# A change to a kernel

A Trainium2 kernel in raw Bass. Each change is traced through the code before it is run; then its result is given, and at the end why.

## The inputs

From the reference program:

~~~python
kernel_name = 'mk_perceiver_d2_seqx_r4_e2bc2f'
~~~

The reference program's inputs, by name, type and shape:

~~~text
x: float32 [1, 256, 512]
ctx_512: float32 [1, 4096, 128]
L0_xattn_Wq: float32 [512, 512]
L0_xattn_Wkv_expand: float32 [1024, 128]
L0_xattn_Wout: float32 [512, 512]
L0_attn_Wq: float32 [512, 1024]
L0_attn_Wk: float32 [512, 2048]
L0_attn_Wv: float32 [512, 2048]
L0_attn_Wb: float32 [512, 16]
L0_attn_Wa: float32 [512, 8]
L0_attn_A_log: float32 [8]
L0_attn_dt_bias: float32 [8]
L0_attn_conv_q_w: float32 [1024, 1, 4]
L0_attn_conv_k_w: float32 [2048, 1, 4]
L0_attn_conv_v_w: float32 [2048, 1, 4]
L0_attn_Wg: float32 [512, 1024]
L0_attn_norm_w: float32 [128]
L0_attn_Wo: float32 [1024, 512]
L0_ffn_gate_w: float32 [64, 512]
L0_ffn_w13: float32 [64, 512, 512]
L0_ffn_w2: float32 [64, 512, 256]
L1_xattn_Wq: float32 [2048, 512]
L1_xattn_w_kc_q: float32 [16, 128, 384]
L1_xattn_w_kc_kv: float32 [16, 128, 128]
L1_xattn_W_qr: float32 [16, 384, 64]
L1_xattn_W_kr: float32 [16, 128, 64]
L1_xattn_Wo: float32 [512, 2048]
L1_attn_mask: int32 [2, 1, 512]
L1_attn_in_proj_w: float32 [8512, 512]
L1_attn_conv_w: float32 [4352, 1, 4]
L1_attn_conv_b: float32 [4352]
L1_attn_A_log: float32 [64]
L1_attn_dt_bias: float32 [64]
L1_attn_D: float32 [64]
L1_attn_norm_w: float32 [4096]
L1_attn_out_proj_w: float32 [512, 4096]
L1_ffn_gate_w: float32 [8, 512]
L1_ffn_w1: float32 [8, 512, 1024]
L1_ffn_w2: float32 [8, 1024, 512]
L1_ffn_w3: float32 [8, 512, 1024]
~~~

## The kernel

This version passes the check below. Parts that the changes do not touch are left out, as marked.

~~~python
from contextlib import ExitStack
import numpy as np
import concourse.bass as bass
from concourse import mybir
F32 = mybir.dt.float32
F32R = mybir.dt.float32r
ACT = mybir.ActivationFunctionType
ALU = mybir.AluOpType
AX_X = mybir.AxisListType.X
P = 128
TOK = 256
TT = TOK // P
D = 512
KT = D // P
# ... lines 15 to 47 left out
class Chain:
    def __init__(self, eng, sem):
        self.eng, self.sem, self.n = eng, sem, 0
# ... lines 51 to 54 left out
    def wait(self):
        self.eng.wait_ge(self.sem, self.n)
    def wait_before_last(self):
        self.eng.wait_ge(self.sem, self.n - 1)
# ... lines 59 to 62 left out
def open_env(nc, ctx, io):
    e = Env()
    e.nc, e.io = nc, io
    def sb(name, shape):
        return ctx.enter_context(nc.sbuf_tensor("sb_" + name, shape, F32))
    e.ps = ctx.enter_context(nc.psum_tensor("banks", [P, 8, 512], F32))
    e.fixed = sb("fixed", [P, C_N])
    e.small = sb("small", [P, S_N])
    e.xres = sb("xres", [P, TT, D])
    e.xnbuf = sb("xnbuf", [P, 2 * TT * D])
    e.xn = e.xnbuf[:, 0:TT * D].rearrange("p (t d) -> p t d", t=TT)
    e.xnT = e.xnbuf[:, TT * D:2 * TT * D].rearrange("p (k t) -> p k t", k=KT)
# ... lines 75 to 83 left out
    e.w_used = ctx.enter_context(nc.semaphore("w_used"))
    e.boot = ctx.enter_context(nc.semaphore("boot"))
    e.n0 = 0
# ... lines 87 to 89 left out
def layer_sems(nc, ctx, tag, names):
    return {n: ctx.enter_context(nc.semaphore(f"{tag}_{n}")) for n in names}
# ... lines 92 to 106 left out
def stream(sp, e, first, count):
    lo = first + RING if first or e.preloaded else 0
    hi = min(first + count + RING, e.slots)
# ... lines 110 to 116 left out
    if turns > 1:
        with sp.Fori(0, turns) as i:
            for u in range(RING):
                sp.wait_ge(e.w_used, i * RING + (lo + u - RING + 1))
# ... lines 121 to 126 left out
def load_slot(sp, e, n, u):
    sp.wait_ge(e.w_used, n - RING + 1)
    sp.dma_start(e.ring[:, u, :], e.io["wall"][n]).then_inc(e.w_in[u], 16)
def slot_in(eng, e, n):
    eng.wait_ge(e.w_in[n % RING], 16 * (n // RING + 1))
    return e.ring[:, n % RING, :]
def ln_vector(dve, e, s):
# ... lines 134 to 142 left out
    for t in range(TT):
        dve.tensor_scalar(e.xn[:, t, :], e.xres[:, t, :], e.mv[:, t, 0:1], e.std[:, t:t + 1],
                          ALU.subtract, ALU.mult).then_inc(s["ln_xn"], 1)
    dve.wait_ge(s["ln_turned"], 1)
    dve.tensor_copy(e.xnT[:, 0:2, :], e.ps[:, 0, :].rearrange("p (k t) -> p k t", k=2)).then_inc(s["ln_done"], 1)
def ln_scalar(act, e, s):
# ... lines 149 to 151 left out
    act.activation(e.xnT[:, 2:4, :], e.ps[:, 1, :].rearrange("p (k t) -> p k t", k=2), ACT.Copy)\
# ... lines 153 to 165 left out
def open_split(sb, scope):
    return [sb(n, [P, 4, KT, P], F32R, scope) for n in ("w_hi", "w_lo")] + \
        [sb(n, [P, KT, TOK], F32R, scope) for n in ("x_hi", "x_lo")]
def tile_of(w, i):
    return w.rearrange("p (k n) -> p k n", k=KT)[:, :, (i % 6) * P:(i % 6 + 1) * P]
def split_x_hi(act, e, s, x_hi):
    act.wait_ge(s["ln_done"], 2)
    act.activation(x_hi[:, :, :], e.xnT[:, :, :], ACT.Copy).then_inc(s["x_hi"], 1)
def split_x_lo(dve, e, s, x_hi, x_lo):
    dve.wait_ge(s["x_hi"], 1)
    dve.tensor_tensor(x_lo[:, :, :], e.xnT[:, :, :], x_hi[:, :, :].bitcast(F32), ALU.subtract).then_inc(s["x_lo"], 1)
def split_w_hi(act, e, s, i, w_hi):
    w = slot_in(act, e, e.n0 + i // 6)
    if i >= 4:
        act.wait_ge(s["tile_mm"], i - 3)
    act.activation(w_hi[:, i % 4, :, :], tile_of(w, i), ACT.Copy).then_inc(s["w_hi"], 1)
def split_w_lo(pool, e, s, i, w_hi, w_lo):
    w = slot_in(pool, e, e.n0 + i // 6)
    pool.wait_ge(s["w_hi"], i + 1)
    pool.tensor_tensor(w_lo[:, i % 4, :, :], tile_of(w, i), w_hi[:, i % 4, :, :].bitcast(F32), ALU.subtract)\
        .then_inc(s["w_lo"], 1)
def project_tile(pe, e, s, i, split):
    w_hi, w_lo, x_hi, x_lo = split
# ... lines 189 to 193 left out
    for k in range(KT):
        out = e.ps[:, i % 4, 0:TOK]
        last = pe.matmul(out, w_hi[:, i % 4, k, :], x_hi[:, k, :], start=(k == 0), stop=False)
        if k == 0 and i and i % 6 == 0:
            last.then_inc(e.w_used, 1)
        pe.matmul(out, w_hi[:, i % 4, k, :], x_lo[:, k, :], start=False, stop=False)
        last = pe.matmul(out, w_lo[:, i % 4, k, :], x_hi[:, k, :], start=False, stop=(k == KT - 1))
# ... lines 201 to 203 left out
def tap_scalar(act, s, i, conv, bank, tap):
    if i >= CR:
        act.wait_ge(s["silu"], i - CR + 1)
    act.activation(conv, bank, ACT.Copy, scale=tap).then_inc(s["tap"], 1)
# ... lines 208 to 228 left out
def layer_l0x(e, first_layer=True):
    nc, ps, fixed = e.nc, e.ps, e.fixed
    NH, HD = 16, 32
    G = 4
    SCALE = float(np.float32(1.0) / np.sqrt(np.float32(HD)))
    n0 = e.n0
    with ExitStack() as ctx:
        def sb(name, shape):
            return ctx.enter_context(nc.sbuf_tensor("l0x_" + name, shape, F32))
        s = layer_sems(nc, ctx, "l0x", LN_SEMS + [
            "k_mm", "v_mm", "q_mm", "kqv", "score_mm", "masked", "top", "prob", "turn_mm", "turned", "o_mm",
            "o_sb", "oT_mm", "oT_sb", "out_mm", "dve_self"])
        ctxT = sb("ctxT", [P, TOK])
        kT = sb("kT", [P, 4, TOK])
        v = sb("v", [P, TT, D])
# ... lines 244 to 248 left out
        o = sb("o", [P, TT, D])
        oT = sb("oT", [P, KT, TOK])
        causal = fixed[:, C_CAUSAL:C_CAUSAL + 2 * P]
        with nc.Block(no_gpsimd_drain=True) as block:
            @block.sync
            def _(sp):
# ... lines 255 to 258 left out
                stream(sp, e, n0, N_L0X)
            @block.tensor
            def _(pe):
                pe.wait_ge(e.boot, 64)
                w = slot_in(pe, e, n0)
# ... lines 264 to 272 left out
                for m in range(4):
                    for k in range(KT):
                        last = pe.matmul(ps[:, 6 + m // 2, (m % 2) * TOK:(m % 2 + 1) * TOK],
                                         w[:, k * D + m * P:k * D + (m + 1) * P], e.xnT[:, k, :],
# ... lines 277 to 279 left out
                pe.nop().then_inc(e.w_used, 1)
                for g in range(4):
                    r = slice(32 * g, 32 * g + 32)
# ... lines 283 to 297 left out
                    last.then_inc(s["turn_mm"], 1)
                    pe.wait_ge(s["turned"], 2 * (g + 1))
                    for m in range(G):
                        h = 4 * m + g
                        hs = slice(HD * h, HD * (h + 1))
# ... lines 303 to 313 left out
                w = slot_in(pe, e, n0 + 1)
                for t in range(TT):
                    for k in range(KT):
                        last = pe.matmul(ps[:, 2 + t, :], oT[:, k, t * P:(t + 1) * P], w[:, k * D:(k + 1) * D],
                                         start=(k == 0), stop=(k == KT - 1))
                    last.then_inc(s["out_mm"], 1)
                pe.wait_ge(s["out_mm"], TT)
                pe.nop().then_inc(e.w_used, 1)
            @block.scalar
            def _(act):
# ... lines 324 to 326 left out
                act.activation(v[:, :, :], ps[:, 4:6, :], ACT.Copy).then_inc(s["kqv"], 1)
                act.wait_ge(s["q_mm"], 1)
                act.activation(qT[:, :, :].rearrange("p a b -> p (a b)"),
                               ps[:, 6:8, :].rearrange("p a b -> p (a b)"), ACT.Copy).then_inc(s["kqv"], 1)
                for g in range(4):
# ... lines 332 to 339 left out
                    act.wait_ge(s["turn_mm"], g + 1)
                    act.activation(pT[:, :, :, :].rearrange("p a b c -> p (a b c)")[:, 1024:1536],
                                   ps[:, 5, :], ACT.Copy)\
                        .then_inc(s["turned"], 1)
            @block.vector
            def _(dve):
# ... lines 346 to 351 left out
                for g in range(4):
                    dve.wait_ge(s["score_mm"], g + 1)
                    if g:
                        dve.wait_ge(s["turn_mm"], g)
# ... lines 356 to 368 left out
                    dve.wait_ge(s["turn_mm"], g + 1)
# ... lines 370 to 383 left out
                for t in range(TT):
                    dve.wait_ge(s["out_mm"], t + 1)
                    me.did(dve.tensor_tensor(e.xres[:, t, :], e.xres[:, t, :], ps[:, 2 + t, :], ALU.add))
        clear_sems(nc, s)
    e.n0 += N_L0X
def layer_moe(e, tag, n_experts, parts, top_k, router_at):
    nc, ps = e.nc, e.ps
    n0 = e.n0
# ... lines 392 to 394 left out
    INNER = 256
    W2 = KT * 2 * INNER
    NV = max(n_experts, 8) + (8 - top_k)
    with ExitStack() as ctx:
        def sb(name, shape, dt=F32):
            return ctx.enter_context(nc.sbuf_tensor(f"{tag}_{name}", shape, dt))
# ... lines 401 to 413 left out
        w2_hi, w2_lo = sb("w2_hi", [P, 2, 2 * D], F32R), sb("w2_lo", [P, 2, 2 * D], F32R)
# ... lines 415 to 426 left out
        def first_hi(act, at):
            b, slot = at[1] % 2, (n0 + at[1]) % RING
            act.wait_ge(e.w_in[slot], at[0] * 16 + 16 * ((n0 + at[1]) // RING + 1))
            if not early(at, 2):
                act.wait_ge(s["first_mm"], count(at, 2, -2))
            act.activation(w1_hi[:, b, :], e.ring[:, slot, 0:W2], ACT.Copy).then_inc(s["w1_hi"], 1)
        def first_lo(dve, at):
            b, slot = at[1] % 2, (n0 + at[1]) % RING
            dve.wait_ge(s["w1_hi"], count(at, 1, 1))
            dve.tensor_tensor(w1_lo[:, b, :], e.ring[:, slot, 0:W2], w1_hi[:, b, :].bitcast(F32), ALU.subtract)\
                .then_inc(s["w1_lo"], 1)
        def second_hi(act, at):
            b, slot = at[1] % 2, (n0 + at[1]) % RING
            if not early(at, 2):
                act.wait_ge(s["second_mm"], count(at, 2, -2))
            act.activation(w2_hi[:, b, :], e.ring[:, slot, W2:SLOT], ACT.Copy).then_inc(s["w2_hi"], 1)
        def second_lo(dve, at):
            b, slot = at[1] % 2, (n0 + at[1]) % RING
            dve.wait_ge(s["w2_hi"], count(at, 1, 1))
            dve.tensor_tensor(w2_lo[:, b, :], e.ring[:, slot, W2:SLOT], w2_hi[:, b, :].bitcast(F32), ALU.subtract)\
                .then_inc(e.w_used, 1)
        def first_half(pe, at):
# ... lines 449 to 452 left out
            for f in range(4):
                out = ps[:, 2 * b + f // 2, (f % 2) * TOK:(f % 2 + 1) * TOK]
                for k in range(KT):
                    w = slice(k * 2 * INNER + f * P, k * 2 * INNER + (f + 1) * P)
# ... lines 457 to 461 left out
        def second_half(pe, at):
            b = at[1] % 2
            pe.wait_ge(s["h_lo"], count(at, 1, 1))
            pe.wait_ge(e.w_used, count(at, 1, n0 + 1))
            if not early(at, 2):
                pe.wait_ge(s["added"], count(at, 2, -2))
            for t in range(TT):
                out, tok = ps[:, 4 + 2 * b + t, :], slice(t * P, (t + 1) * P)
                for k in range(2):
                    w = slice(k * D, (k + 1) * D)
# ... lines 472 to 488 left out
        def inner_hi(act, at):
# ... lines 490 to 493 left out
            act.activation(h_hi[:, b, :, :].rearrange("p k t -> p (k t)"), h[:, b, :], ACT.Copy)\
                .then_inc(s["h_hi"], 1)
        def inner_lo(dve, at):
            b = at[1] % 2
            dve.wait_ge(s["h_hi"], count(at, 1, 1))
            dve.tensor_tensor(h_lo[:, b, :, :].rearrange("p k t -> p (k t)"), h[:, b, :],
                              h_hi[:, b, :, :].rearrange("p k t -> p (k t)").bitcast(F32), ALU.subtract)\
# ... lines 501 to 536 left out
        def all_steps(eng, step):
            for u in range(RING):
                step(eng, (0, u))
            with eng.Fori(1, TURNS - 1) as i:
                for u in range(RING):
                    step(eng, (i, u))
            for u in range(RING):
                step(eng, (TURNS - 1, u))
        with nc.Block(no_gpsimd_drain=True) as block:
            @block.sync
            def _(sp):
                if tag == "l0f":
                    rope_sync(sp, e)
                stream(sp, e, n0, steps)
# ... lines 551 to 568 left out
            def _(act):
# ... lines 570 to 573 left out
                act.activation(x_hi[:, :, :], e.xnT, ACT.Copy).then_inc(s["x_hi"], 1)
# ... lines 575 to 585 left out
            def _(dve):
# ... lines 587 to 591 left out
                dve.tensor_tensor(x_lo[:, :, :], e.xnT, x_hi[:, :, :].bitcast(F32), ALU.subtract)\
# ... lines 593 to 623 left out
                me.did(dve.tensor_tensor(comb[:, :, :], prob[:, :, 0:n_experts], left[:, :, 0:n_experts],
                                         ALU.subtract))
# ... lines 626 to 632 left out
    e.n0 += steps
# ... lines 634 to 666 left out
def layer_l0a(e):
    nc, ps = e.nc, e.ps
    n0 = e.n0
# ... lines 670 to 676 left out
    with ExitStack() as ctx:
        def sb(name, shape, dt=F32, scope=ctx):
            return scope.enter_context(nc.sbuf_tensor("l0a_" + name, shape, dt))
        s = layer_sems(nc, ctx, "l0a", LN_SEMS + SPLIT_SEMS + [
# ... lines 681 to 686 left out
            "sq", "ss_mm", "rms", "rinv", "rb_mm", "gated", "y", "out_mm"])
        big = {i: sb(f"big{i}", [P, 4096]) for i in (0, 1, 3, 4, 5)}
        mid = {i: sb(f"mid{i}", [P, 2048]) for i in (0, 3)}
        with ExitStack() as scope:
            split = open_split(sb, scope)
# ... lines 692 to 723 left out
        S = big[1][:, 2048:4096].rearrange("p (b h d) -> p b h d", b=2, h=NH)
        sq = big[3][:, 0:2048].rearrange("p (h t) -> p h t", h=NH)
        yT = big[3][:, 2048:4096].rearrange("p (h t) -> p h t", h=NH)
# ... lines 727 to 743 left out
        with nc.Block(no_gpsimd_drain=True) as block:
            @block.sync
            def _(sp):
                stream(sp, e, n0, N_L0A)
            @block.tensor
            def _(pe):
# ... lines 750 to 773 left out
                for i in range(TILES):
# ... lines 775 to 778 left out
                    project_tile(pe, e, s, i, split)
                pe.wait_ge(s["silu"], TILES)
                pe.nop().then_inc(e.w_used, 1)
# ... lines 782 to 831 left out
                for h in range(NH):
                    if h >= 2:
                        pe.wait_ge(s["g_sb"], h - 1)
                    for c in range(NC):
                        at = slice(c * P, (c + 1) * P)
# ... lines 837 to 870 left out
                def level_xy(n):
# ... lines 872 to 879 left out
                    for c in range(NC):
                        at = slice(c * P, (c + 1) * P)
# ... lines 882 to 893 left out
                for c in range(NC):
                    at = slice(c * P, (c + 1) * P)
# ... lines 896 to 936 left out
                for t in range(TT):
                    for h in range(NH):
                        w = slot_in(pe, e, n0 + 8 + h // 4)
                        last = pe.matmul(ps[:, 6 + t, :], yT[:, h, t * P:(t + 1) * P],
                                         w[:, (h % 4) * D:(h % 4 + 1) * D], start=(h == 0), stop=(h == NH - 1))
                    last.then_inc(s["out_mm"], 1)
                pe.wait_ge(s["out_mm"], TT)
                for _ in range(2):
                    pe.nop().then_inc(e.w_used, 1)
            @block.scalar
            def _(act):
                me = Chain(act, s["act_self"])
                ln_scalar(act, e, s)
                split_x_hi(act, e, s, split[2])
                for i in range(AHEAD):
                    split_w_hi(act, e, s, i, split[0])
# ... lines 953 to 961 left out
                me.did(act.activation(r_negA, r_negA, ACT.Copy, scale=-1.0))
# ... lines 963 to 965 left out
                for i in range(CONV_TILES):
                    if i + AHEAD < TILES:
                        split_w_hi(act, e, s, i + AHEAD, split[0])
# ... lines 969 to 973 left out
                    act.activation(pad[:, i % CR, 3:3 + TOK], ps[:, i % 4, 0:TOK], ACT.Copy).then_inc(s["tile_ev"], 1)
# ... lines 975 to 982 left out
                for i in range(CONV_TILES, TILES):
                    if i + AHEAD < TILES:
                        split_w_hi(act, e, s, i + AHEAD, split[0])
# ... lines 986 to 988 left out
                    if i == CONV_TILES:
                        act.wait_ge(s["cols_mm"], 1)
                        act.activation(cols[:, 0:112], ps[:, 5, 0:112], ACT.Copy).then_inc(s["cols"], 1)
# ... lines 992 to 994 left out
                def squared(n, bank):
# ... lines 996 to 999 left out
                for h in range(NH):
                    act.wait_ge(s["kt_mm"], h + 1)
                    squared(n, ps[:, h % 2, :])
                    n += 1
                    act.activation(ktm[:, h, :, :].rearrange("p c d -> p (c d)"), ps[:, h % 2, :], ACT.Copy)\
                        .then_inc(s["kt_sb"], 1)
                    if h % 2 == 0:
                        act.wait_ge(s["qt_mm"], h // 2 + 1)
                        squared(n, ps[:, 2 + h // 2 % 2, :])
                        n += 1
                        act.activation(qtm[:, h:h + 2, :, :].rearrange("p h t d -> p (h t d)"),
                                       ps[:, 2 + h // 2 % 2, :], ACT.Copy).then_inc(s["qt_sb"], 1)
# ... lines 1012 to 1014 left out
                for m in range(2 * NC):
                    c, x = divmod(m, 2)
                    act.wait_ge(s["kn_mm"], m + 1)
                    act.activation(keyT[:, 4 * x:4 * x + 4, c * P:(c + 1) * P],
                                   ps[:, x, :].rearrange("p (h r) -> p h r", h=4), ACT.Copy).then_inc(s["kn_sb"], 1)
                for j in range(4):
                    act.wait_ge(s["qn_mm"], j + 1)
                    act.activation(QT[:, 2 * j:2 * j + 2, :].rearrange("p h t -> p (h t)"), ps[:, 2 + j % 2, :],
                                   ACT.Copy).then_inc(s["qn_sb"], 1)
                act.wait_ge(s["scan"], NH)
                for c in range(NC):
                    act.wait_ge(s["kb_mm"], 2 * c + 2)
                    act.activation(KbT[:, 4:8, c * P:(c + 1) * P], ps[:, 5, :].rearrange("p (h r) -> p h r", h=4),
                                   ACT.Copy).then_inc(s["kb_a"], 1)
                for j in range(4):
                    act.wait_ge(s["qc_mm"], j + 1)
                    act.activation(QcT[:, 2 * j:2 * j + 2, :].rearrange("p h t -> p (h t)"), ps[:, j % 2, :],
                                   ACT.Copy).then_inc(s["qc_sb"], 1)
                for n in range(NH, NH * LEVELS):
# ... lines 1034 to 1036 left out
                    act.activation(Y[:, n % 2, :, :].rearrange("p c d -> p (c d)"), ps[:, n % 2, :], ACT.Copy)\
                        .then_inc(s["y_sb"], 1)
                for c in range(NC):
                    for x in range(2):
# ... lines 1041 to 1043 left out
                        act.activation(U[:, 4 * x:4 * x + 4, :].rearrange("p h d -> p (h d)"), ps[:, 2 + x, :],
                                       ACT.Copy).then_inc(s["u_sb"], 1)
                    act.wait_ge(s["o_mm"], c + 1)
                    act.activation(OT[:, :, c * CTOK:(c + 1) * CTOK],
                                   ps[:, 6 + c % 2, :].rearrange("p (h t) -> p h t", h=NH), ACT.Copy)\
# ... lines 1049 to 1056 left out
            def _(pool):
                for i in range(TILES):
                    split_w_lo(pool, e, s, i, *split[0:2])
# ... lines 1060 to 1074 left out
                for c in range(1, NC - 1):
                    for x in range(2):
# ... lines 1077 to 1079 left out
                        hh = slice(4 * x, 4 * x + 4)
# ... lines 1081 to 1083 left out
            def _(dve):
                me = Chain(dve, s["dve_self"])
                ln_vector(dve, e, s)
                split_x_lo(dve, e, s, split[2], split[3])
# ... lines 1088 to 1101 left out
                def rows_end():
# ... lines 1103 to 1106 left out
                    for c in range(NC):
                        at = slice(c * P, (c + 1) * P)
# ... lines 1109 to 1192 left out
                for n in range(NH * LEVELS):
                    l, h = divmod(n, NH)
                    x, xt = (v[:, h, :, :].rearrange("p c d -> p (c d)") for v in (X, XT))
                    if l == 0:
                        dve.wait_ge(s["y_mm"], n + 1)
                        dve.tensor_tensor(x, ident4, ps[:, n % 2, :], ALU.subtract).then_inc(s["x_up"], 1)
                        dve.wait_ge(s["g_mm"], NH)
                        dve.tensor_tensor(xt, ident4, CTm[:, n % 2, :, :].rearrange("p c d -> p (c d)"),
                                          ALU.subtract).then_inc(s["xt_up"], 1)
# ... lines 1202 to 1206 left out
                    if l < LEVELS - 1:
                        dve.wait_ge(s["x_up"], n - NH + 1)
                        dve.tensor_tensor(x, x, ps[:, 2 + n % 2, :], ALU.subtract).then_inc(s["x_up"], 1)
                    dve.tensor_tensor(xt, xt, ps[:, 4 + n % 2, :], ALU.subtract).then_inc(s["xt_up"], 1)
                dve.wait_ge(s["ct"], NH * LEVELS)
                for c in range(NC):
                    for x in range(2):
                        hh = slice(4 * x, 4 * x + 4)
# ... lines 1215 to 1225 left out
                    for x in range(2):
                        hh = slice(4 * x, 4 * x + 4)
# ... lines 1228 to 1237 left out
                dve.scalar_tensor_tensor(out=yT[:, :, :], in0=OT[:, :, :], scalar=small[:, S_ANORM:S_ANORM + 1],
# ... lines 1239 to 1243 left out
                flat = yT[:, :, :].rearrange("p h t -> p (h t)")
                dve.tensor_tensor(flat, flat, ps[:, 2:6, :].rearrange("p a n -> p (a n)"), ALU.mult)\
                    .then_inc(s["y"], 1)
                for t in range(TT):
                    dve.wait_ge(s["out_mm"], t + 1)
                    me.did(dve.tensor_tensor(e.xres[:, t, :], e.xres[:, t, :], ps[:, 6 + t, :], ALU.add))
        clear_sems(nc, s)
    e.n0 += N_L0A
# ... lines 1252 to 1258 left out
def open_rope(e, ctx):
    nc = e.nc
    def sb(name, shape):
        return ctx.enter_context(nc.sbuf_tensor("rope_" + name, shape, F32))
# ... lines 1263 to 1290 left out
def layer_l1x(e):
    nc, ps = e.nc, e.ps
    n0 = e.n0
# ... lines 1294 to 1297 left out
    PAIRS = NH // 2
    with ExitStack() as ctx:
        def sb(name, shape, dt=F32, scope=ctx):
            return scope.enter_context(nc.sbuf_tensor("l1x_" + name, shape, dt))
        s = layer_sems(nc, ctx, "l1x", LN_SEMS + [
            "dve_self", "tables", "kvT_mm", "kvT_hi", "kvT_lo", "kv_hi", "kv_lo", "q_mm", "q_sb", "big_mm", "big_d", "rotated", "qr_mm", "qr_sb",
            "q2_mm", "q2_sb", "cur_in", "cur", "score_mm", "tops", "top", "exp", "turn_mm", "p_hi", "p_lo", "ctx_mm",
            "taken", "take", "rescale", "cT_mm", "cT_sb", "lat_mm", "lat_sb", "out_mm"])
        kvT_hi, kvT_lo = sb("kvT_hi", [P, CTX], F32R), sb("kvT_lo", [P, CTX], F32R)
        kv = sb("kv", [P, CT, 2, P], F32R)
        with ExitStack() as scope:
            rope_q = sb("rope_q", [P, 2, 3, TOK], scope=scope)
            q1 = sb("q1", [P, 2, TOK], scope=scope)
            rc = sb("rc", [P, 3, TOK], scope=scope)
            qr = sb("qr", [64, 2, TOK], scope=scope)
# ... lines 1313 to 1330 left out
        def all_steps(eng, step):
# ... lines 1332 to 1334 left out
            with eng.Fori(1, PAIRS) as i:
# ... lines 1336 to 1338 left out
            last = PAIRS - 1
# ... lines 1340 to 1343 left out
        with nc.Block(no_gpsimd_drain=True) as block:
            @block.sync
            def _(sp):
                sp.dma_start(rope_q[:, :, :, :].rearrange("p a b c -> p (a b c)"), e.io["rope_q"])\
                    .then_inc(s["tables"], 16)
                stream(sp, e, n0, N_L1X)
            @block.tensor
            def _(pe):
# ... lines 1352 to 1361 left out
                def q_of(h):
                    w = head(slot_in(pe, e, n0 + h // 2), h)
                    if h >= 2:
                        pe.wait_ge(s["q_sb"], h - 1)
                    for k in range(KT):
                        last = pe.matmul(ps[:, h % 2, 0:TOK], w[:, L1X_WQ + k * P:L1X_WQ + (k + 1) * P],
                                         e.xnT[:, k, :], start=(k == 0), stop=(k == KT - 1))
                        if k == 0 and used[0]:
                            last.then_inc(e.w_used, 1)
                            used[0] = False
                    last.then_inc(s["q_mm"], 1)
                def big_of(h):
                    w = head(e.ring[:, (n0 + h // 2) % RING, :], h)
# ... lines 1375 to 1382 left out
                def qr_of(h):
                    w = head(e.ring[:, (n0 + h // 2) % RING, :], h)
# ... lines 1385 to 1391 left out
                def q2_of(h):
                    w = head(e.ring[:, (n0 + h // 2) % RING, :], h)
# ... lines 1394 to 1400 left out
                for h in range(NH + 3):
# ... lines 1402 to 1407 left out
                    if h >= 3:
                        if used[0]:
                            pe.wait_ge(s["q2_mm"], h - 3)
                            pe.nop().then_inc(e.w_used, 1)
# ... lines 1412 to 1414 left out
                pe.nop().then_inc(e.w_used, 1)
                pe.wait_ge(s["q2_sb"], NH)
                def score(at, b):
# ... lines 1418 to 1424 left out
                    out, q = ps[:, b, :], slice(qt * P, (qt + 1) * P)
                    k = slice(half * 2048 + b * 512, half * 2048 + (b + 1) * 512)
# ... lines 1427 to 1430 left out
                def turn_group(at, q):
# ... lines 1432 to 1440 left out
                    last.then_inc(s["turn_mm"], 1)
# ... lines 1442 to 1487 left out
                def latent(j):
                    w = slot_in(pe, e, n0 + PAIRS + j // 2)
# ... lines 1490 to 1492 left out
                    for x in range(2):
                        h = 2 * j + x
                        at = 4 * D + (h % 4) * P
# ... lines 1496 to 1498 left out
                def project(j):
                    pe.wait_ge(s["lat_sb"], j + 1)
                    w = slot_in(pe, e, n0 + PAIRS + j // 2)
                    for x in range(2):
                        h = 2 * j + x
                        for t in range(TT):
                            last = pe.matmul(ps[:, 6 + t, :], cx[:, h, t * P:(t + 1) * P],
                                             w[:, (h % 4) * D:(h % 4 + 1) * D], start=(h == 0), stop=(h == NH - 1))
                            if j % 2 == 0 and x == 0 and t == 0 and j:
                                last.then_inc(e.w_used, 1)
                    if j == PAIRS - 1:
                        last.then_inc(s["out_mm"], 1)
                pe.wait_ge(s["take"], TAKE * 4 * PAIRS)
                for j in range(PAIRS + 2):
                    if j < PAIRS:
                        turn_pair(j)
                    if 1 <= j <= PAIRS:
# ... lines 1516 to 1518 left out
                pe.wait_ge(s["out_mm"], 1)
                pe.nop().then_inc(e.w_used, 1)
            @block.scalar
            def _(act):
                for g in range(CT // 4):
                    act.wait_ge(s["kvT_mm"], g + 1)
                    act.activation(kvT_hi[:, g * 512:(g + 1) * 512], ps[:, 2 + g % 6, :], ACT.Copy)\
                        .then_inc(s["kvT_hi"], 1)
                ln_scalar(act, e, s)
                for h in range(NH + 3):
                    if h == 4:
                        act.activation(kv[:, :, 0, :], e.kvr[:, :, :], ACT.Copy).then_inc(s["kv_hi"], 1)
                    if h < NH:
# ... lines 1532 to 1534 left out
                        act.activation(q1[:, h % 2, :], ps[:, h % 2, 0:TOK], ACT.Copy).then_inc(s["q_sb"], 1)
                    if 2 <= h <= NH + 1:
# ... lines 1537 to 1540 left out
                        act.activation(qr[:, x % 2, :], ps[0:64, 4 + x % 2, 0:TOK], ACT.Copy)\
                            .then_inc(s["qr_sb"], 1)
                    if h >= 3:
                        x = h - 3
                        act.wait_ge(s["q2_mm"], x + 1)
                        act.activation(q2T[:, x, :], ps[:, 6 + x % 2, 0:TOK], ACT.Copy).then_inc(s["q2_sb"], 1)
                def hi(at, q):
                    turn, u = at
                    n = (turn * SUBS + u) * 4 + q
                    act.wait_ge(s["turn_mm"], n + 1)
                    if not (isinstance(turn, int) and n < 4):
                        act.wait_ge(s["ctx_mm"], n - 3)
                    act.activation(pT_hi[:, q, :, :].rearrange("p a b -> p (a b)"), ps[:, 4 + q % 2, :], ACT.Copy)\
# ... lines 1554 to 1579 left out
                for j in range(PAIRS):
                    act.wait_ge(s["lat_mm"], j + 1)
                    act.activation(cx[:, 2 * j:2 * j + 2, :].rearrange("p a b -> p (a b)"), ps[:, 2 + j % 2, :],
                                   ACT.Copy).then_inc(s["lat_sb"], 1)
            @block.gpsimd
            def _(pool):
# ... lines 1586 to 1588 left out
                def rest(x):
                    pool.tensor_tensor(cur_lo[:, x, :], cur[:, x, :], cur_hi[:, x, :].bitcast(F32), ALU.subtract)\
# ... lines 1591 to 1596 left out
                with pool.Fori(1, PAIRS) as i:
# ... lines 1598 to 1604 left out
            def _(dve):
                me = Chain(dve, s["dve_self"])
                for g in range(CT // 4):
                    dve.wait_ge(s["kvT_hi"], g + 1)
                    dve.tensor_tensor(kvT_lo[:, g * 512:(g + 1) * 512], ps[:, 2 + g % 6, :],
                                      kvT_hi[:, g * 512:(g + 1) * 512].bitcast(F32), ALU.subtract)\
# ... lines 1611 to 1613 left out
                for h in range(NH):
                    if h == 4:
                        dve.wait_ge(s["kv_hi"], 1)
                        dve.tensor_tensor(kv[:, :, 1, :], e.kvr[:, :, :], kv[:, :, 0, :].bitcast(F32), ALU.subtract)\
# ... lines 1618 to 1656 left out
                def lo(at, q):
                    n = (at[0] * SUBS + at[1]) * 4 + q
                    dve.wait_ge(s["p_hi"], n + 1)
                    dve.tensor_tensor(pT_lo[:, q, :, :].rearrange("p a b -> p (a b)"), ps[:, 4 + q % 2, :],
                                      pT_hi[:, q, :, :].rearrange("p a b -> p (a b)").bitcast(F32), ALU.subtract)\
# ... lines 1662 to 1724 left out
                dve.wait_ge(s["take"], TAKE * 4 * PAIRS)
                for j in range(PAIRS):
                    dve.wait_ge(s["cT_mm"], j + 1)
                    if j >= 2:
                        dve.wait_ge(s["lat_mm"], j - 1)
                    dve.tensor_copy(ccT[:, j % 2, 0:2, :].rearrange("p a b -> p (a b)"), ps[:, j % 2, :])\
                        .then_inc(s["cT_sb"], 1)
                dve.wait_ge(s["out_mm"], 1)
                for t in range(TT):
                    dve.tensor_tensor(e.xres[:, t, :], e.xres[:, t, :], ps[:, 6 + t, :], ALU.add)\
                        .then_inc(s["cT_sb"], 1)
        clear_sems(nc, s)
    e.n0 += N_L1X
def layer_l1a(e):
    nc, ps = e.nc, e.ps
    n0 = e.n0
    NH, HD = 64, 64
    INNER = NH * HD
    F = INNER // P
    CONV_TILES = 2 + F
    ROWS_MIDDLE, ROWS_END = (8, 14, 20), 28
    GROUPS = 8
    GH = NH // GROUPS
    PAIRS = NH // 2
    with ExitStack() as ctx:
        def sb(name, shape, dt=F32, scope=ctx):
            return scope.enter_context(nc.sbuf_tensor("l1a_" + name, shape, dt))
        s = layer_sems(nc, ctx, "l1a", LN_SEMS + SPLIT_SEMS + [
            "tap",
# ... lines 1754 to 1760 stand in the diff
        Bt = sb("Bt", [P, P])
        GT = sb("GT", [P, TT, P])
        L = sb("L", [P, 2, 2, TT, P])
        M = sb("M", [P, 2, 2, TT, P])
        st = sb("st", [P, 512])
        sg = sb("sg", [P, TT, 512])
        y = sb("y", [P, TT, 512])
        dtm = sb("dtm", [P, 3, NH])
# ... lines 1769 to 1777 stand in the diff
        conv = flat[:, 1536:1536 + CR * TOK].rearrange("p (b n) -> p b n", b=CR)
        xf = flat[:, 3072:3072 + 4 * TOK].rearrange("p (b n) -> p b n", b=4)
        r_x, r_a, r_y, r_z, r_e = (flat[0:64, 4096 + i * TOK:4096 + (i + 1) * TOK] for i in range(5))
        r_0 = flat[0:64, 5376:5504]
        r_c = flat[0:64, 5504:5632]
# ... lines 1783 to 1788 stand in the diff
        def squares(act, g, me):
            for c in range(TT):
                act.wait_ge(s["y"], 2 * g + c + 1)
                if 2 * g + c:
                    act.wait_ge(s["squared"], 2 * g + c)
                act.activation(junk[:, :], y[:, c, :], ACT.Square, accum_out=ssq[:, c, g:g + 1])\
                    .then_inc(s["squared"], 1)
        with nc.Block(no_gpsimd_drain=True) as block:
            @block.sync
            def _(sp):
                stream(sp, e, n0, N_L1A)
            @block.tensor
            def _(pe):
                ln_tensor(pe, e, s)
                for k in range(KT):
                    last = pe.matmul(ps[0:64, 4, 0:TOK], small[:, S_MDT + 64 * k:S_MDT + 64 * k + 64], e.xnT[:, k, :],
                                     start=(k == 0), stop=(k == KT - 1))
                last.then_inc(s["dt_mm"], 1)
                def turn_x(j):
                    pe.wait_ge(s["silu"], 2 * j + 4)
                    if j >= 2:
                        pe.wait_ge(s["xt_sb"], j - 1)
                    for t in range(TT):
                        for x in range(2):
                            last = pe.transpose(ps[:, 6 + j % 2, t * 256 + x * P:t * 256 + (x + 1) * P],
                                                xf[:, (2 * j + x) % 4, t * P:(t + 1) * P], ident)
                    last.then_inc(s["xt_mm"], 1)
                for i in range(CONV_TILES):
                    project_tile(pe, e, s, i, split)
                    if i >= 8 and i % 2 == 0:
                        turn_x((i - 8) // 2)
                for j in range((CONV_TILES - 8) // 2, F // 2):
                    turn_x(j)
                pe.nop().then_inc(e.w_used, 1)
                for c in range(TT):
                    at = slice(c * P, (c + 1) * P)
# ... lines 1825 to 1841 left out
                def diagonal(q):
                    g = q // 4
                    pe.wait_ge(s["m"], q + 1)
                    if q % 4 == 0:
                        pe.wait_ge(s["xdt"], 2 * g + 2)
                        if g:
                            pe.wait_ge(s["diag_read"], 2 * g)
                    for x in range(2):
                        h = 2 * q + x
                        for c in range(TT):
                            last = pe.matmul(ps[:, 2 + c, (h % GH) * HD:(h % GH + 1) * HD], M[:, q % 2, x, c, :],
                                             xdt[:, c, h * HD:(h + 1) * HD], start=True, stop=True)
                    last.then_inc(s["diag_mm"], 1)
                def gates(g, c):
                    w = slot_in(pe, e, n0 + 6 + g)
# ... lines 1857 to 1859 left out
                    for k in range(KT):
                        last = pe.matmul(ps[:, 5, :], e.xnT[:, k, c * P:(c + 1) * P], w[:, k * 512:(k + 1) * 512],
                                         start=(k == 0), stop=(k == KT - 1))
                        if k == 0 and c == 0 and g:
                            last.then_inc(e.w_used, 1)
                    last.then_inc(s["gate_mm"], 1)
                def state(g):
                    pe.wait_ge(s["xs"], g + 1)
                    if g:
                        pe.wait_ge(s["off_read"], g)
                    pe.matmul(ps[:, 4, :], Bt[:, :], xsg[:, g % 2, :], start=True, stop=True).then_inc(s["st_mm"], 1)
                def off(g):
                    pe.wait_ge(s["st_sb"], g + 1)
                    pe.matmul(ps[:, 4, :], BC[:, 1, P:TOK], st[:, :], start=True, stop=True).then_inc(s["off_mm"], 1)
                def turn_y(g):
                    for c in range(TT):
                        pe.wait_ge(s["y"], 2 * g + c + 1)
                        if g:
                            pe.wait_ge(s["yT"], 2 * g + c - 1)
                        for j in range(4):
                            last = pe.transpose(ps[:, 6 + c, j * P:(j + 1) * P], y[:, c, j * P:(j + 1) * P], ident)
                        last.then_inc(s["turn_mm"], 1)
                decays(0)
                decays(1)
                for g in range(GROUPS):
                    gates(g, 0)
                    for q in range(4 * g, 4 * g + 4):
                        diagonal(q)
                        if q + 2 < PAIRS:
                            decays(q + 2)
                        if q == 4 * g + 1 and g:
                            turn_y(g - 1)
                    gates(g, 1)
# ... lines 1893 to 1908 stand in the diff
                me = Chain(act, s["act_self"])
                ln_scalar(act, e, s)
                split_x_hi(act, e, s, split[2])
                for i in range(AHEAD):
                    split_w_hi(act, e, s, i, split[0])
                def silu(i):
                    act.wait_ge(s["conv"], i + 1)
                    if i >= 6:
                        act.wait_ge(s["xt_mm"], (i - 4) // 2)
                    out = BC[:, i, :] if i < 2 else xf[:, (i - 2) % 4, :]
                    act.activation(out, conv[:, i % CR, :], ACT.Silu, bias=small[:, S_MBIAS + i:S_MBIAS + i + 1])\
                        .then_inc(s["silu"], 1)
                def turned_x(j):
                    act.wait_ge(s["xt_mm"], j + 1)
                    act.activation(xh[:, :, j * 256:(j + 1) * 256], ps[:, 6 + j % 2, :].rearrange("p (t n) -> p t n", t=TT),
                                   ACT.Copy).then_inc(s["xt_sb"], 1)
                me.did(act.activation(r_negA, small[0:64, S_MHEAD:S_MHEAD + 1], ACT.Exp))
                me.wait()
                me.did(act.activation(r_negA, r_negA, ACT.Copy, scale=-1.0))
                softplus_scalar(act, r_a, r_y, s)
                me.wait()
                act.wait_ge(s["pads"], 1)
                done = 0
                for i in range(CONV_TILES):
                    if i + AHEAD < CONV_TILES:
                        split_w_hi(act, e, s, i + AHEAD, split[0])
# ... lines 1935 to 1939 left out
                    act.activation(pad[:, i % CR, 3:3 + TOK], ps[:, i % 4, 0:TOK], ACT.Copy).then_inc(s["tile_ev"], 1)
                    if i >= SILU_LAG:
                        silu(i - SILU_LAG)
                    if i == ROWS_MIDDLE[-1] + 2:
                        act.wait_ge(s["sp_done"], 1)
                        act.activation(r_e, r_z, ACT.Exp, scale=r_negA).then_inc(s["decay"], 1)
                    if i >= 10 and i % 2 == 0:
                        turned_x(done)
                        done += 1
                for i in range(CONV_TILES - SILU_LAG, CONV_TILES):
                    silu(i)
                while done < F // 2:
                    turned_x(done)
                    done += 1
                act.wait_ge(s["gt_mm"], 1)
                act.activation(GT[:, :, :].rearrange("p c n -> p (c n)"), ps[:, 5, 0:TOK], ACT.Copy).then_inc(s["gt_sb"], 1)
                act.activation(Bt[:, :], ps[:, 5, 2 * P:3 * P], ACT.Copy).then_inc(s["gt_sb"], 1)
                act.wait_ge(s["cols_mm"], 1)
                act.activation(dtm[:, :, :].rearrange("p c h -> p (c h)"), ps[:, 4, 0:3 * NH], ACT.Copy)\
                    .then_inc(s["cols"], 1)
                for g in range(GROUPS):
                    for c in range(TT):
                        act.wait_ge(s["gate_mm"], 2 * g + c + 1)
                        if g:
                            act.wait_ge(s["y"], 2 * g + c - 1)
                        act.activation(sg[:, c, :], ps[:, 5, :], ACT.Silu).then_inc(s["gate"], 1)
                        if g and c == 0:
                            squares(act, g - 1, me)
                    act.wait_ge(s["st_mm"], g + 1)
                    if g:
                        act.wait_ge(s["off_mm"], g)
                    act.activation(st[:, :], ps[:, 4, :], ACT.Copy).then_inc(s["st_sb"], 1)
# ... lines 1972 to 1977 stand in the diff
                    split_w_lo(pool, e, s, i, *split[0:2])
                pool.wait_ge(s["cols"], 1)
                pool.wait_ge(s["xt_sb"], F // 2)
                for g in range(GROUPS):
                    at, hh = slice(g * 512, (g + 1) * 512), slice(g * GH, (g + 1) * GH)
                    def by_head(ap):
                        return ap.rearrange("p (h d) -> p h d", d=HD)
                    for c in range(TT):
                        pool.tensor_tensor(by_head(xdt[:, c, at]), by_head(xh[:, c, at]),
                                           bcast_last(dtm[:, c, hh], (P, GH, HD)), ALU.mult).then_inc(s["xdt"], 1)
                    pool.wait_ge(s["xdt"], 2 * g + 2)
                    for c in range(TT):
                        pool.tensor_tensor(by_head(xh[:, c, at]), by_head(xh[:, c, at]),
                                           bcast_last(small[:, S_MD + g * GH:S_MD + (g + 1) * GH], (P, GH, HD)),
                                           ALU.mult).then_inc(s["xd"], 1)
                    pool.wait_ge(s["ends"], 4 * g + 4)
                    if g >= 2:
                        pool.wait_ge(s["st_mm"], g - 1)
                    pool.tensor_tensor(by_head(xsg[:, g % 2, :]), by_head(xdt[:, 0, at]),
                                       bcast_last(dend[:, hh], (P, GH, HD)), ALU.mult).then_inc(s["xs"], 1)
            @block.vector
            def _(dve):
                me = Chain(dve, s["dve_self"])
                ln_vector(dve, e, s)
                split_x_lo(dve, e, s, split[2], split[3])
                dve.memset(pad[:, :, :], 0.0).then_inc(s["pads"], 1)
# ... lines 2004 to 2027 left out
                def pair(q):
# ... lines 2029 to 2036 left out
                    if q >= 2:
                        dve.wait_ge(s["diag_mm"], q - 1)
# ... lines 2039 to 2045 left out
                def outputs(g):
                    at, hh = slice(g * 512, (g + 1) * 512), slice(g * GH, (g + 1) * GH)
                    base = 5 * g
                    dve.wait_ge(s["diag_mm"], 4 * g + 4)
                    dve.wait_ge(s["xd"], 2 * g + 2)
                    if g:
                        dve.wait_ge(s["turn_mm"], 2 * g)
                        dve.wait_ge(s["squared"], 2 * g)
                    dve.tensor_tensor(y[:, 0, :], ps[:, 2, :], xh[:, 0, at], ALU.add).then_inc(s["diag_read"], 1)
                    dve.tensor_tensor(xh[:, 1, at], ps[:, 3, :], xh[:, 1, at], ALU.add).then_inc(s["diag_read"], 1)
                    dve.wait_ge(s["gate"], 2 * g + 1)
                    dve.wait_ge(s["diag_read"], 2 * g + 2)
                    dve.tensor_tensor(y[:, 0, :], y[:, 0, :], sg[:, 0, :], ALU.mult).then_inc(s["y"], 1)
                    dve.wait_ge(s["off_mm"], g + 1)
                    dve.tensor_tensor(by_head(y[:, 1, :]), by_head(ps[:, 4, :]), bcast_last(dtm[:, 2, hh], (P, GH, HD)),
                                      ALU.mult).then_inc(s["off_read"], 1)
                    dve.wait_ge(s["off_read"], g + 1)
                    dve.tensor_tensor(y[:, 1, :], y[:, 1, :], xh[:, 1, at], ALU.add).then_inc(s["t_step"], 1)
                    dve.wait_ge(s["t_step"], g + 1)
                    dve.wait_ge(s["gate"], 2 * g + 2)
                    dve.tensor_tensor(y[:, 1, :], y[:, 1, :], sg[:, 1, :], ALU.mult).then_inc(s["y"], 1)
                def turned_y(g):
                    for c in range(TT):
                        dve.wait_ge(s["turn_mm"], 2 * g + c + 1)
                        dve.tensor_tensor(ybuf[:, 4 * g:4 * g + 4, c * P:(c + 1) * P],
                                          ps[:, 6 + c, :].rearrange("p (f n) -> p f n", n=P),
                                          bcast_last(small[:, S_MNORM + 4 * g:S_MNORM + 4 * g + 4], (P, 4, P)),
                                          ALU.mult).then_inc(s["yT"], 1)
                dve.wait_ge(s["cols_mm"], 1)
                for g in range(GROUPS):
                    for q in range(4 * g, 4 * g + 4):
                        pair(q)
                        if q == 4 * g + 2 and g:
                            turned_y(g - 1)
                    outputs(g)
                turned_y(GROUPS - 1)
                dve.wait_ge(s["squared"], 2 * GROUPS)
                me.did(dve.tensor_reduce(rms[:, :], ssq[:, :, :], AX_X, ALU.add))
                me.wait()
                dve.nop().then_inc(s["ln_xn"], 1)
# ... lines 2086 to 2092 stand in the diff
        clear_sems(nc, s)
    e.n0 += N_L1A
def _ktiles(wT):
    k, n = wT.shape
    return wT.reshape(k // P, P, n).transpose(1, 0, 2).reshape(P, -1)
def _slot(*parts):
    out = np.zeros((P, SLOT), np.float32)
    at = 0
    for a in parts:
        out[:a.shape[0], at:at + a.shape[1]] = a
        at += a.shape[1]
    return out
def slots_l0x(i):
    wq = np.asarray(i["L0_xattn_Wq"]).T
    wkv = np.asarray(i["L0_xattn_Wkv_expand"]).T
    wout = np.asarray(i["L0_xattn_Wout"]).T
    return [_slot(_ktiles(wq), wkv), _slot(_ktiles(wout))]
def fixed_columns():
    out = np.zeros((P, C_N), np.float32)
    for r in range(4):
        out[:, C_ID + r * P:C_ID + (r + 1) * P] = np.eye(P)
    a = np.arange(P)
    for l in range(7):
        b = 1 << l
        s, r = a[:, None], a[None, :]
        out[:, C_LEVEL + l * P:C_LEVEL + (l + 1) * P] = \
            (s // (2 * b) == r // (2 * b)) & (s % (2 * b) < b) & (r % (2 * b) >= b)
# ... lines 2120 to 2200 left out
def build_program(nc, io):
    with ExitStack() as ctx:
# ... lines 2203 to 2206 left out
        with ExitStack() as rope:
# ... lines 2208 to 2218 left out
def kernel(**inputs):
# ... lines 2220 to 2230 left out
    io["out"] = nc.dram_tensor("out", (TOK, D), F32, kind="ExternalOutput").ap()
    build_program(nc, io)
    r = run_bass_kernel_spmd(nc, [arrays], core_ids=[0])
    return r.results[0]["out"].reshape(1, TOK, D)
~~~

## The check

Each version is built for the chip and then run in the instruction-level simulator with its race detector on. The run must end, and the outputs must be finite and agree with the reference within bounds. A version can fail by a data race, a semaphore race, a deadlock, NaN or inf, wrong values, a read of memory that it has not written, or a refusal by the build. The simulator fills memory that was never written with NaN and refuses most reads of bytes that still belong to an earlier tile.

## Change 1, to the kernel above

~~~diff
--- before.py
+++ after.py
@@ -1754,7 +1754,7 @@
             "dve_self", "act_self", "dt_mm", "tile_mm", "tile_ev", "pads", "conv", "silu", "xt_mm", "xt_sb", "sp_abs",
             "sp_exp", "sp_done", "decay", "rows", "cols_mm", "cols", "gt_mm", "gt_sb", "btm_sb", "eb_mm", "scan",
             "m", "ends", "xdt", "xd", "xs", "diag_mm", "st_mm", "st_sb", "off_mm", "off_read", "gate_mm", "gate",
-            "t_step", "y", "diag_read", "turn_mm", "yT", "squared", "out_mm"])
+            "t_step", "y", "diag_read", "turn_mm", "yT", "squared", "o_hi", "o_lo", "y_hi", "y_lo", "unit_mm"])
         xh = sb("xh", [P, TT, INNER])
         ybuf = sb("ybuf", [P, F, TOK])
         BC = sb("BC", [P, 2, TOK])
@@ -1769,9 +1769,10 @@
         dend = sb("dend", [P, NH])
         ssq = sb("ssq", [P, TT, GROUPS])
         rms = sb("rms", [P, TT])
-        with ExitStack() as scope:
-            split = open_split(sb, scope)
-        xdt = sb("xdt", [P, TT, INNER])
+        UNITS = F // 2
+        def unit_weights(eng, u):
+            w = slot_in(eng, e, n0 + 6 + GROUPS + u // 2)
+            return w[:, (u % 2) * 2 * D:(u % 2 + 1) * 2 * D].rearrange("p (f n) -> p f n", f=2)
         small, ident, ident4 = e.small, e.ident, e.ident4
         flat = ybuf[:, :, :].rearrange("p f t -> p (f t)")
         pad = flat[:, 0:CR * 259].rearrange("p (b n) -> p b n", b=CR)
@@ -1783,6 +1784,12 @@
         r_negA = flat[0:64, 5632:5633]
         rowbuf = sb("rowbuf", [64, TOK])
         xsg = sb("xsg", [P, 2, 512])
+        with ExitStack() as scope:
+            split = open_split(sb, scope)
+        with ExitStack() as scope:
+            xdt = sb("xdt", [P, TT, INNER], F32, scope)
+        o_hi, o_lo = sb("o_hi", [P, 2, 2, D], F32R), sb("o_lo", [P, 2, 2, D], F32R)
+        y_hi, y_lo = sb("y_hi", [P, 2, 2, TOK], F32R), sb("y_lo", [P, 2, 2, TOK], F32R)
         junk = e.xn[:, 0, :]
         def taps(i, j):
             return small[:, S_MCONV + 4 * i + j:S_MCONV + 4 * i + j + 1]
@@ -1893,16 +1900,23 @@
                     state(g)
                     off(g)
                 turn_y(GROUPS - 1)
-                pe.wait_ge(s["yT"], 2 * GROUPS)
-                for f in range(F):
-                    w = slot_in(pe, e, n0 + 6 + GROUPS + f // 4)
-                    for t in range(TT):
-                        last = pe.matmul(ps[:, t, :], ybuf[:, f, t * P:(t + 1) * P], w[:, (f % 4) * D:(f % 4 + 1) * D],
-                                         start=(f == 0), stop=(f == F - 1))
-                        if f % 4 == 0 and t == 0:
-                            last.then_inc(e.w_used, 1)
-                last.then_inc(s["out_mm"], 1)
-                pe.wait_ge(s["out_mm"], 1)
+                for u in range(UNITS):
+                    pe.wait_ge(s["y_lo"], u + 1)
+                    pe.wait_ge(s["o_lo"], u + 1)
+                    for f in range(2):
+                        for t in range(TT):
+                            at = slice(t * P, (t + 1) * P)
+                            first, end = u == 0 and f == 0, u == UNITS - 1 and f == 1
+                            last = pe.matmul(ps[:, t, :], y_hi[:, u % 2, f, at], o_hi[:, u % 2, f, :], start=first,
+                                             stop=False)
+                            if u % 2 == 0 and f == 0 and t == 0:
+                                last.then_inc(e.w_used, 1)
+                            pe.matmul(ps[:, t, :], y_hi[:, u % 2, f, at], o_lo[:, u % 2, f, :], start=False,
+                                      stop=False)
+                            last = pe.matmul(ps[:, t, :], y_lo[:, u % 2, f, at], o_hi[:, u % 2, f, :], start=False,
+                                             stop=end)
+                    last.then_inc(s["unit_mm"], 1)
+                pe.wait_ge(s["unit_mm"], UNITS)
                 pe.nop().then_inc(e.w_used, 1)
             @block.scalar
             def _(act):
@@ -1972,6 +1986,15 @@
                 squares(act, GROUPS - 1, me)
                 act.wait_ge(s["ln_xn"], TT + 1)
                 act.activation(rms[:, :], rms[:, :], ACT.Sqrt, bias=e.eps, scale=1.0 / INNER).then_inc(s["ln_std"], 1)
+                act.wait_ge(s["diag_mm"], PAIRS)
+                act.wait_ge(s["xs"], GROUPS)
+                for u in range(UNITS):
+                    w = unit_weights(act, u)
+                    if u >= 2:
+                        act.wait_ge(s["unit_mm"], u - 1)
+                    act.activation(o_hi[:, u % 2, :, :], w, ACT.Copy).then_inc(s["o_hi"], 1)
+                    act.wait_ge(s["yT"], min(2 * (u // 2 + 1), 2 * GROUPS))
+                    act.activation(y_hi[:, u % 2, :, :], ybuf[:, 2 * u:2 * u + 2, :], ACT.Copy).then_inc(s["y_hi"], 1)
             @block.gpsimd
             def _(pool):
                 for i in range(CONV_TILES):
@@ -2086,7 +2109,15 @@
                 dve.wait_ge(s["ln_std"], 2)
                 me.did(dve.reciprocal(rms[:, :], rms[:, :]))
                 me.wait()
-                dve.wait_ge(s["out_mm"], 1)
+                for u in range(UNITS):
+                    w = unit_weights(dve, u)
+                    dve.wait_ge(s["o_hi"], u + 1)
+                    dve.tensor_tensor(o_lo[:, u % 2, :, :], w, o_hi[:, u % 2, :, :].bitcast(F32), ALU.subtract)\
+                        .then_inc(s["o_lo"], 1)
+                    dve.wait_ge(s["y_hi"], u + 1)
+                    dve.tensor_tensor(y_lo[:, u % 2, :, :], ybuf[:, 2 * u:2 * u + 2, :],
+                                      y_hi[:, u % 2, :, :].bitcast(F32), ALU.subtract).then_inc(s["y_lo"], 1)
+                dve.wait_ge(s["unit_mm"], UNITS)
                 for t in range(TT):
                     me.did(dve.scalar_tensor_tensor(out=e.xres[:, t, :], in0=ps[:, t, :], scalar=rms[:, t:t + 1],
                                                     in1=e.xres[:, t, :], op0=ALU.mult, op1=ALU.add))
~~~

### Trace

1. The hunks in order.
 - Semaphore list: "out_mm" goes; "o_hi", "o_lo", "y_hi", "y_lo" and "unit_mm" come, a net four more.
 - Allocation: `split` and `xdt` leave their old place; `UNITS = F // 2` and `unit_weights` are added.
 - After `xsg`: `split` in a scope, `xdt` in a second scope, then `o_hi`, `o_lo`, `y_hi`, `y_lo` in F32R.
 - Tensor: the output projection becomes 16 units of three F32R products into banks 0 and 1.
 - Scalar: waits on "diag_mm" and "xs", then writes `o_hi` and `y_hi` per unit.
 - Vector: writes `o_lo` and `y_lo` per unit; the final wait moves to "unit_mm".

2. Constants. INNER is 64*64 = 4096, F = 32, UNITS = 16, PAIRS = 32, GROUPS = 8, CONV_TILES = 34. No printed line of this layer still uses "out_mm". The new sbuf names share text with semaphore names, but so do `xdt` and "xdt", one a tensor and one a semaphore. Four more semaphores leave the layer at about sixty, below the 256 on the core, of which some are reserved.

3. Does the space grow? Bytes per partition: `w_hi` and `w_lo` are 4*4*128*4 = 8192 each, `x_hi` and `x_lo` 4*256*4 = 4096 each, so `split` is 24576. `xdt` is 2*4096*4 = 32768. `o_hi` and `o_lo` are 2*2*512*4 = 8192 each, `y_hi` and `y_lo` 2*2*256*4 = 4096 each, 24576 together. Before, from the same base: max(24576, 32768 + 1024 + 4096) = 37888. After: 1024 + 4096 + max(24576, 32768, 24576) = 37888. The peak is the same.

4. The new operands lie over `xdt`: `o_hi` and `o_lo` cover its first 16384 bytes (c = 0), `y_hi` and `y_lo` the first 8192 bytes of c = 1. Can a write land while `xdt` is still live? The printed readers of `xdt` are `diagonal` on the tensor engine and Pool's `xsg` product, which reads `xdt[:, 0, at]`. `diagonal` increments "diag_mm" once per q, 32 in all, on its last matmul; the Trainium skill's TensorE page states that matmuls complete in program order. Pool increments "xs" once per g, 8 in all. The scalar engine has `act.wait_ge(s["diag_mm"], PAIRS)` and `act.wait_ge(s["xs"], GROUPS)` before its first write. Pool's writes of `xdt` precede both, through "xdt". The vector writes follow "o_hi" and "y_hi". The overlap with `split` is older still: its tiles are consumed by `project_tile` before any `diagonal`. The lines of `decays` and `pair` are partly left out; nothing printed shows them touching `xdt`. The printed accesses are ordered.

5. `xdt` over `split`: the move keeps this overlap, and Pool still waits for "cols" and for "xt_sb" at 16 before the first `xdt` write. The last `turn_x` stands after the loop of all 34 `project_tile` calls, so "xt_sb" at 16 means that the projections are complete. `rowbuf` and `xsg` now lie in front of the shared area, so neither is overlaid.

6. Indices of the weights. Old: slot n0 + 14 + f//4, columns (f % 4)*512. New: slot n0 + 14 + u//2, columns (u % 2)*1024, split into two of 512. For u = 0 these are f = 0, 1; for u = 7, slot n0 + 17, columns 1024 to 2048, f = 14, 15; for u = 15, slot n0 + 21, f = 30, 31. They agree with 2u + f. Shapes: `o_hi[:, u % 2, :, :]` is [128, 2, 512], as is w; `y_hi[:, u % 2, :, :]` is [128, 2, 256], as is `ybuf[:, 2u:2u+2, :]`.

7. Is `ybuf` complete when read? `turned_y(g)` writes tiles 4g to 4g+3 with two "yT" increments. Unit u needs g = u//2, and the wait is for 2*(u//2 + 1): 2 at u = 0, 8 at u = 7, 16 at u = 15. The vector engine's read in `y_lo` is of bytes it wrote itself, but it waits for `y_hi`, whose writer waited for "yT", so a semaphore chain orders it.

8. Double buffers. At u = 2 the scalar engine reuses half 0 after `act.wait_ge(s["unit_mm"], u - 1)`, that is 1: unit 0 has been multiplied. At u = 9 it waits for 8 (units 0 to 7), at u = 15 for 14 (units 0 to 13). "unit_mm" is on the last matmul of a unit, both t and f included. `o_lo` and `y_lo` inherit the guard through "o_hi" at u+1 and "y_hi" at u+1. It also protects the unfinished reads of the hi tile by the vector engine, because the tensor engine waits for "o_lo" and "y_lo" first.

9. Ring release. The tensor engine no longer reads the slots; scalar and vector do. Can a slot be refilled while they read? The increment is on the first matmul of each even u, behind `pe.wait_ge(s["o_lo"], u + 1)`. At u = 2 it releases slot n0 + 14; by then "o_lo" has reached 3, so both readers finished units 0 and 1. At u = 0 it releases the last gate slot, whose matmuls are earlier on the tensor engine. The increments are at u = 0, 2, ..., 14: eight, as before with f % 4 == 0, plus the last nop behind "unit_mm" at 16, which releases n0 + 21. The counts agree with the ring, and the `w_in` waits are met by one load each, since the next load of that ring slot needs a release after both readers.

10. Can it stop? `gates` takes slot g before releasing slot g-1, so the ring holds at least two. With two, slot n0 + 14 loads once n0 + 12 is released in `gates(7, 0)`, and n0 + 15 loads after the first matmul of unit 0, which needs only "o_lo" and "y_lo" at 1. The vector engine reaches its units after `reciprocal`, which waits for the scalar Sqrt; the scalar engine issues that Sqrt before its new waits. No cycle closes.

11. PSUM. Banks 0 and 1 were formerly guarded by "yT" at 16. Now unit 0 waits for "y_lo" at 1, which the vector engine gives after all `pair`, `outputs` and `turned_y` calls, a later point; the scalar engine's earlier work also precedes it through "y_hi". `first` is true for u = 0, f = 0 at each t, so each bank gets one starting matmul; `end` is true for u = 15, f = 1. The two groups are in different banks, so no zero region is shared. The vector engine reads them after "unit_mm" at 16, with no matmul left.

12. Legality and values. Both matmul operands are F32R, as in `project_tile`; the stationary slice has 128 columns, the output 512 fp32, one bank. Scalar writes F32R from F32, and vector subtracts through `.bitcast(F32)`, all SBUF operands starting at partition 0. Hi*hi + hi*lo + lo*hi omits only lo*lo, a tiny term. `rms` is still applied per token at the end, after `me.wait()`.

13. Weighing: no fault was found. The riskiest access is the scalar write of `o_hi` over `xdt`, closed by the waits on "diag_mm" at 32 and "xs" at 8; next comes the ring release on behalf of other engines, closed by `pe.wait_ge(s["o_lo"], u + 1)`. What remains open is the left-out lines. The forecast is a pass.

Verdict before the run: it passes the check (chance of passing: 87 in 100).

### Result

The version passed the check.

## Why change 1 passed

A near version failed with a data race:

~~~text
RaceCondition: Single-core race (core 0)
WRITE(l1a_xdt) without proper synchronization with prior op READ(l1a_rowbuf) which is PE instruction #10430, but this WRITE is only synchronized with PE instructions through #10424.
Prior Instruction I-10458 :  PE Matmult out=[dt.float32@banks_set+256:[[4096, 128], [1, 256]]] in=[dt.float32@l1a_rowbuf_set:[[256, 64], [1, 256]], dt.float32@sb_fixed_set+33:[[1857, 64], [0, 128]]] start_tensor_calc=True stop_tensor_calc=True tile_size=(64, 128) tile_position=(0, 0)  update:S[l1a_eb_mm]++1
[cut]
~~~

From that version to this one:

~~~diff
--- before.py
+++ after.py
@@ -1770,10 +1770,4 @@
         ssq = sb("ssq", [P, TT, GROUPS])
         rms = sb("rms", [P, TT])
-        with ExitStack() as scope:
-            split = open_split(sb, scope)
-        with ExitStack() as scope:
-            xdt = sb("xdt", [P, TT, INNER], F32, scope)
-        o_hi, o_lo = sb("o_hi", [P, 2, 2, D], F32R), sb("o_lo", [P, 2, 2, D], F32R)
-        y_hi, y_lo = sb("y_hi", [P, 2, 2, TOK], F32R), sb("y_lo", [P, 2, 2, TOK], F32R)
         UNITS = F // 2
         def unit_weights(eng, u):
@@ -1791,4 +1785,10 @@
         rowbuf = sb("rowbuf", [64, TOK])
         xsg = sb("xsg", [P, 2, 512])
+        with ExitStack() as scope:
+            split = open_split(sb, scope)
+        with ExitStack() as scope:
+            xdt = sb("xdt", [P, TT, INNER], F32, scope)
+        o_hi, o_lo = sb("o_hi", [P, 2, 2, D], F32R), sb("o_lo", [P, 2, 2, D], F32R)
+        y_hi, y_lo = sb("y_hi", [P, 2, 2, TOK], F32R), sb("y_lo", [P, 2, 2, TOK], F32R)
         junk = e.xn[:, 0, :]
         def taps(i, j):
@@ -1985,4 +1985,6 @@
                     act.activation(st[:, :], ps[:, 4, :], ACT.Copy).then_inc(s["st_sb"], 1)
                 squares(act, GROUPS - 1, me)
+                act.wait_ge(s["ln_xn"], TT + 1)
+                act.activation(rms[:, :], rms[:, :], ACT.Sqrt, bias=e.eps, scale=1.0 / INNER).then_inc(s["ln_std"], 1)
                 act.wait_ge(s["diag_mm"], PAIRS)
                 act.wait_ge(s["xs"], GROUPS)
@@ -1994,6 +1996,4 @@
                     act.wait_ge(s["yT"], min(2 * (u // 2 + 1), 2 * GROUPS))
                     act.activation(y_hi[:, u % 2, :, :], ybuf[:, 2 * u:2 * u + 2, :], ACT.Copy).then_inc(s["y_hi"], 1)
-                act.wait_ge(s["ln_xn"], TT + 1)
-                act.activation(rms[:, :], rms[:, :], ACT.Sqrt, bias=e.eps, scale=1.0 / INNER).then_inc(s["ln_std"], 1)
             @block.gpsimd
             def _(pool):
~~~

The easiest break is where `rowbuf` and `xsg` land. Leaving a scope frees its bytes for the next tensor, so the four new operands fall on `xdt`, and anything allocated after them can too.

The near version opened both scopes before `rowbuf = sb("rowbuf", [64, TOK])`. `xdt` is 32768 bytes per partition and the four operands 24576. `rowbuf` (1024) and `xsg` (4096) therefore fell on `xdt` bytes 24576 to 29696, inside its c = 1 half. The message names that overlap: `WRITE(l1a_xdt)` against a PE read of `l1a_rowbuf` that increments `l1a_eb_mm`. The writer is likely Pool's `xdt[:, c, at]` product. The message says it was synchronized with PE only through #10424, while the read is #10430. By the sizes, the bytes shared with `rowbuf` belong to g = 4, c = 1.

The passing version allocates `rowbuf` and `xsg` before the scopes, so they share nothing with `xdt`. The overlay of the four operands on `xdt` is ordered by `act.wait_ge(s["diag_mm"], PAIRS)` and `act.wait_ge(s["xs"], GROUPS)`, which stand before the first `o_hi` write. The diff also moves the scalar Sqrt ahead of the units. That hunk does not touch the reported race; it opens a wait cycle that the near version also held, since there the Sqrt stood behind `act.wait_ge(s["unit_mm"], u - 1)` while the vector engine's units stand behind `dve.wait_ge(s["ln_std"], 2)`.

The deciding rule, that scoped bytes are reused, comes from the allocation code and the message.

On a chip. No chip run of this version is shown, and a pass in the simulator leaves that open.

The trace in hindsight. The forecast was right. Step 5 decided it with "`rowbuf` and `xsg` now lie in front of the shared area, so neither is overlaid", and step 4 closed the overlay that remains. Recounted: 37888 bytes before and after, "diag_mm" at 32, "xs" at 8, "unit_mm" at 16. Step 2's "about sixty" semaphores rests on unprinted lists. Step 4 left `decays` and `pair` open, and step 11 did not say which left-out lines use banks 0 and 1; the pass closes both for the simulator only. Step 5 stated the fact but did not show the danger of the other order.

To carry over. When tensors are allocated over a closed scope, add up which later tensors also fall inside the freed bytes, and check each one's readers and writers against the freed tensor's readers and writers, not only the tensors meant to share.
